# A change to a kernel

A Trainium2 kernel in Tile. Each change is traced through the code before it is run; then its result is given, and at the end why.

## The inputs

From the reference program:

~~~python
kernel_name = 'mk_conv_attn_hybrid_d2_conv_nchw128_a59702'
def setup_inputs(seed: int = 0):
    np.random.seed(seed)
    _w = jnp.asarray
    def _rec_inputs():
        import jax
        import jax.numpy as jnp
        _gk = jax.random.key(seed)
        x = -0.0006537 + 1.001 * jax.random.normal(jax.random.fold_in(_gk, 1), (8, 128, 48, 48), jnp.float32)
        return x
    x = _rec_inputs()
    def _L0_conv_setup():
        import jax, jax.numpy as jnp
        import numpy as np
        EMB = 16
        def _pos_table(side_len, d=EMB):
            pe = np.array([[p / np.power(10000.0, 2 * (j // 2) / d) for j in range(d)] if p != 0 else np.zeros(d) for p in range(side_len)])
            pe[1:, 0::2] = np.sin(pe[1:, 0::2])
            pe[1:, 1::2] = np.cos(pe[1:, 1::2])
            return jnp.asarray(pe, dtype=jnp.float32)
        def _pos_embeddings(side_len, d=EMB):
            t = _pos_table(side_len, d).reshape(d, side_len)
            px = jnp.broadcast_to(t[:, :, None], (d, side_len, side_len))
            py = jnp.broadcast_to(t[:, None, :], (d, side_len, side_len))
            return jnp.concatenate([px, py], axis=0)
        key = jax.random.key(seed)
        ks = jax.random.split(key, 7)
        B, C, S = (8, 128, 48)
        K = V = 128
        Cin = C + 2 * EMB
        sc = 0.02
        return {'x': jax.random.normal(ks[0], (B, C, S, S), dtype=jnp.float32), 'Wq': jax.random.normal(ks[1], (K, Cin), dtype=jnp.float32) * sc, 'bq': jax.random.normal(ks[2], (K,), dtype=jnp.float32) * sc, 'Wk': jax.random.normal(ks[3], (K, Cin), dtype=jnp.float32) * sc, 'bk': jax.random.normal(ks[4], (K,), dtype=jnp.float32) * sc, 'Wv': jax.random.normal(ks[5], (V, Cin), dtype=jnp.float32) * sc, 'bv': jax.random.normal(ks[6], (V,), dtype=jnp.float32) * sc}
    _L0_conv_all = _L0_conv_setup()
    _L0_conv_in = {k: v for k, v in _L0_conv_all.items() if k in ('Wq', 'bq', 'Wk', 'bk', 'Wv', 'bv', )}
    del _L0_conv_all
    def _L1_attn_setup():
        import jax, jax.numpy as jnp
        import numpy as np
        TEMPERATURE = 1.0
        key = jax.random.key(seed)
        x = jax.random.normal(key, (4, 4096, 128), dtype=jnp.float32)
        return {'x': x}
    _L1_attn_all = _L1_attn_setup()
    _L1_attn_in = {k: v for k, v in _L1_attn_all.items() if k in ()}
    del _L1_attn_all
    def _L1_ffn_setup():
        import jax, jax.numpy as jnp
        import numpy as np
        BN_EPS = 1e-05
        key = jax.random.key(seed)
        k1, k2, k3 = jax.random.split(key, 3)
        B, T, I, H = (64, 2048, 128, 128)
        x = jax.random.normal(k1, (B, T, I), dtype=jnp.float32)
        W = jax.random.normal(k2, (H, I), dtype=jnp.float32) * (1.0 / np.sqrt(I))
        V = jnp.linalg.qr(jax.random.normal(k3, (H, H), dtype=jnp.float32))[0]
        gamma = jnp.ones((H,), dtype=jnp.float32)
        beta = jnp.zeros((H,), dtype=jnp.float32)
        return {'x': x, 'W': W, 'V': V, 'gamma': gamma, 'beta': beta}
    _L1_ffn_all = _L1_ffn_setup()
    _L1_ffn_in = {k: v for k, v in _L1_ffn_all.items() if k in ('W', 'V', 'gamma', 'beta', )}
    del _L1_ffn_all
    return {
        "x": x,
        "L0_conv_Wq": _L0_conv_in["Wq"],
        "L0_conv_bq": _L0_conv_in["bq"],
        "L0_conv_Wk": _L0_conv_in["Wk"],
        "L0_conv_bk": _L0_conv_in["bk"],
        "L0_conv_Wv": _L0_conv_in["Wv"],
        "L0_conv_bv": _L0_conv_in["bv"],
        "L1_ffn_W": _L1_ffn_in["W"],
        "L1_ffn_V": _L1_ffn_in["V"],
        "L1_ffn_gamma": _L1_ffn_in["gamma"],
        "L1_ffn_beta": _L1_ffn_in["beta"],
    }
~~~

## The kernel

This version passes the check below. Parts that the changes do not touch are left out, as marked.

~~~python
import math
from collections import deque
from contextlib import ExitStack
from functools import partial
import numpy as np
import concourse.bass as bass
import concourse.tile as tile
from concourse import mybir
from concourse.bass import ds, ts
from concourse.masks import make_identity
from concourse._compat import with_exitstack
F32 = mybir.dt.float32
AF = mybir.ActivationFunctionType
ALU = mybir.AluOpType
AX = mybir.AxisListType
PSUM = bass.MemoryType.PSUM
DRAM = bass.MemoryType.DRAM
EMB = 16
NPE = 2 * EMB
GROUPS = 32
MASKED = -10000.0
SEGS = 96
SEG_GROUPS = 3
# ... lines 24 to 37 left out
    py = np.broadcast_to(t[:, None, :], (EMB, side, side))
# ... lines 39 to 41 left out
def general_path(ctx: ExitStack, tc: tile.TileContext, x, wq, bq, wk, bk, wv, bv, w_ffn, v_ffn, gamma, beta, pe, out):
    nc = tc.nc
    B, C, H, W = x.shape
    N = H * W
    P = 128
# ... lines 47 to 49 left out
    QC = 384
    NQ = N // QC
    QB = QC // P
    SCALE = 1.0 / math.sqrt(P)
    x_v = x.rearrange("b c h w -> b c (h w)")
    cpool = ctx.enter_context(tc.tile_pool(name="const", bufs=1))
    dpool = ctx.enter_context(tc.tile_pool(name="dram", bufs=1, space=DRAM))
    xs = cpool.tile([P, N, B], F32, tag="xs", name="xs")
    t2_d = dpool.tile([P, B, N], F32, tag="t2_d", name="t2_d")
    ident = cpool.tile([P, P], F32, tag="ident", name="ident")
# ... lines 60 to 64 left out
    stats = cpool.tile([P, B * NQ, 6], F32, tag="stats", name="stats")
    w1 = cpool.tile([P, P], F32, tag="w1", name="w1")
    w1T = cpool.tile([P, P], F32, tag="w1T", name="w1T")
    vT_f = cpool.tile([P, P], F32, tag="vT_f", name="vT_f")
    nc.scalar.dma_start(w1, w_ffn)
    gb = cpool.tile([P, 2], F32, tag="gb", name="gb")
# ... lines 71 to 77 left out
    with ExitStack() as actx:
        apool = actx.enter_context(tc.tile_pool(name="aconst", bufs=1))
        big = actx.enter_context(tc.tile_pool(name="big", bufs=1))
        big2 = actx.enter_context(tc.tile_pool(name="big2", bufs=2))
# ... lines 82 to 84 left out
        work = actx.enter_context(tc.tile_pool(name="work", bufs=2))
        small = actx.enter_context(tc.tile_pool(name="small", bufs=3))
# ... lines 87 to 91 left out
        def psum_t(name):
            return ps_t.tile([P, CH], F32, tag="t", name=name)
# ... lines 94 to 96 left out
        def load_x(b):
            xbuf[b] = big2.tile([P, N], F32, tag="x", name=f"x_{b}")
            for h in range(2):
                nc.sync.dma_start(xbuf[b][:, ts(h, N // 2)], x_v[b, :, ts(h, N // 2)])
        load_x(0)
        pe_sb = apool.tile([NPE + 1, N], F32, tag="pe", name="pe_sb")
# ... lines 103 to 140 left out
        tp = psum_t("tp_ffn")
# ... lines 142 to 151 left out
        def group_norm(b):
            xt = xbuf[b]
            c = {}
            def part1():
                st = small.tile([P, NQ, 6], F32, tag="gn_st", name=f"gn_st_{b}")
# ... lines 157 to 172 left out
            def part3():
                tp = psum_t(f"gn_v_{b}")
                nc.tensor.matmul(tp[:, 0:1], grp, c["e"], start=True, stop=True)
                rs = small.tile([P, 1], F32, tag="gn_rs", name=f"gn_rs_{b}")
                rsqrt(small, rs, tp[:, 0:1], 1e-5, "gn")
                c["rs"] = rs
            def part4():
                xn = big2.tile([P, N], F32, tag="xhat", name=f"xn_{b}")
# ... lines 181 to 183 left out
        def project(b):
            xn = xnbuf.pop(b)
# ... lines 186 to 188 left out
            for n0 in range(0, N, CH):
                n = min(CH, N - n0)
                for j, dst, scale in ((0, q, SCALE), (1, k, 1.0), (2, vT, 1.0)):
                    ps = psum_s(f"pj_{b}_{n0}_{j}")
# ... lines 193 to 205 left out
        def causal_attention(b, q, k, vT):
# ... lines 207 to 228 left out
            def exponentials(i, ss, nm):
                cs = small.tile([P, 8], F32, tag="cs", name=f"cs_{b}_{i}")
                ps = []
# ... lines 232 to 240 left out
            def attend(i, ps, cs):
# ... lines 242 to 256 left out
                before = None
                for j in range(len(ch)):
# ... lines 259 to 262 left out
                    before = (j, pT)
# ... lines 264 to 271 left out
                on = work.tile([P, P], F32, tag="on", name=f"on_{b}_{i}")
                nc.vector.tensor_scalar_mul(on, o[:, 0:P], rl)
                return on
            def tail(i, on):
# ... lines 276 to 280 left out
                def tokens():
# ... lines 282 to 284 left out
                    st = small.tile([P, 6], F32, tag="st", name=f"st_{b}_{i}")
# ... lines 286 to 288 left out
                    rs = small.tile([P, 1], F32, tag="rs", name=f"rs_{b}_{i}")
                    rsqrt(small, rs, mv[:, 1:2], 1e-5, "l1")
                    c["mv"], c["rs"] = mv, rs
                def normed():
# ... lines 293 to 299 left out
            before = None
            for i in range(NB):
# ... lines 302 to 307 left out
                before = (i, *exponentials(i, ss, nm))
# ... lines 309 to 313 left out
        def full_attention(b, xhT, xh, done):
            xt = xbuf[b]
            LAG = 2
            def tail(j, o, acc):
# ... lines 318 to 329 left out
                def tokens():
# ... lines 331 to 333 left out
                    x2 = work.tile([P, QC], F32, tag="x2", name=f"x2_{b}_{j}")
                    nc.vector.tensor_copy(x2, tp[:, :QC])
                    mv = small.tile([P, QB, 2], F32, tag="mv2", name=f"mv2_{b}_{j}")
                    for g in range(QB):
                        st = small.tile([P, 6], F32, tag="st2", name=f"st2_{b}_{j}_{g}")
                        nc.vector.bn_stats(st, x2[:, ts(g, P)])
                        nc.vector.bn_aggr(mv[:, g, :], st)
                    rs = small.tile([P, QB], F32, tag="rs2", name=f"rs2_{b}_{j}")
                    rsqrt(small, rs, mv[:, :, 1], 1e-5, "l2")
                    c["x2"], c["mv"], c["rs"] = x2, mv, rs
                def normed():
                    x2 = c["x2"]
# ... lines 346 to 352 left out
                        nc.tensor.transpose(tp[:, ts(g, P)], c["x2"][:, ts(g, P)], ident)
# ... lines 354 to 359 left out
            for j in range(NQ):
                o = psum_o(f"o1_{b}_{j}")
                acc = work.tile([P, QC], F32, tag="acc", name=f"acc_{b}_{j}")
                ps = {}
# ... lines 364 to 391 left out
    LS = N // SEGS
    TS = 8 * LS
    TZ = CH // B
    with ExitStack() as rctx:
        rc = rctx.enter_context(tc.tile_pool(name="rconst", bufs=1))
# ... lines 397 to 433 left out
        for t in range(N):
# ... lines 435 to 447 left out
            if ss == TS - 1:
# ... lines 449 to 452 left out
                g, s0 = divmod(jj * TS // LS, SEGS // SEG_GROUPS)
# ... lines 454 to 457 left out
        self.steps, self.at, self.done = deque(steps), at, 0
class Stream:
    HOP = 0.15
    def __init__(self):
        self.now, self.chains = 0.0, []
        self.free = {"DVE": 0.0, "ACT": 0.0, "POOL": 0.0}
    def spend(self, cost, ready=0.0):
        self.now = max(self.now, ready) + cost
        return self.now
    def then(self, at, ops):
        for engine, us in ops:
            if engine:
                at = max(at + self.HOP, self.free[engine]) + us
# ... lines 471 to 474 left out
    def add(self, steps, after=0.0):
        chain = Chain(steps, self.now + after)
        self.chains.append(chain)
        return chain
# ... lines 479 to 484 left out
        chain.at = self.then(end, ops)
        work()
    def tick(self):
        for _ in range(2):
# ... lines 489 to 492 left out
    def advance(self, chain, done):
        while chain.done < done:
            self.run(chain)
    def finish(self, chain):
        while chain.steps:
            self.run(chain)
        self.now = max(self.now, chain.at)
@with_exitstack
def fast_path(ctx: ExitStack, tc: tile.TileContext, x, pe, w_ffn, out, x_tok, w_qkv, w_pos, v_t, gamma_beta, flag):
    nc = tc.nc
    B, C, H, W = x.shape
    N = H * W
    P = 128
    assert C == P and N % P == 0
    NB = N // P
    CH = 512
    QC = 384
    NQ = N // QC
    QB = QC // P
    SCALE = 1.0 / math.sqrt(P)
    US = 4 / 2400.0
    x_v = x.rearrange("b c h w -> b c (h w)")
    cpool = ctx.enter_context(tc.tile_pool(name="const", bufs=1))
    dpool = ctx.enter_context(tc.tile_pool(name="dram", bufs=1, space=DRAM))
    LS = N // SEGS
    SG = SEGS // SEG_GROUPS
    SJ = QC // LS
    wx = cpool.tile([P, LS, B, SEGS], F32, tag="wx", name="wx")
    t2_d = dpool.tile([SEG_GROUPS, P, LS, B, SG], F32, tag="t2_d", name="t2_d")
    LM = LS - 4
    posb_d = dpool.tile([P, NQ, 3, QC], F32, tag="posb_d", name="posb_d")
    SQ = 32
    R = P // SQ
    ident = cpool.tile([P, P], F32, tag="ident", name="ident")
    make_identity(nc, ident)
# ... lines 528 to 531 left out
    stats = cpool.tile([P, B * NQ, 6], F32, tag="stats", name="stats")
    bound = cpool.tile([P, B], F32, tag="bound", name="bound")
    w1 = cpool.tile([P, P], F32, tag="w1", name="w1")
    w1T = cpool.tile([P, P], F32, tag="w1T", name="w1T")
    vT_f = cpool.tile([P, P], F32, tag="vT_f", name="vT_f")
    gb = cpool.tile([P, 2], F32, tag="gb", name="gb")
# ... lines 538 to 542 left out
    with ExitStack() as actx:
        apool = actx.enter_context(tc.tile_pool(name="aconst", bufs=1))
        big = actx.enter_context(tc.tile_pool(name="big", bufs=1))
        t1p = actx.enter_context(tc.tile_pool(name="t1p", bufs=NQ))
        pp = actx.enter_context(tc.tile_pool(name="pp", bufs=6))
        pbp = actx.enter_context(tc.tile_pool(name="pbp", bufs=2))
        tpool = actx.enter_context(tc.tile_pool(name="tpool", bufs=2))
        gpool = actx.enter_context(tc.tile_pool(name="gpool", bufs=3))
        qp = actx.enter_context(tc.tile_pool(name="qp", bufs=4))
        work = actx.enter_context(tc.tile_pool(name="work", bufs=2))
        work1 = actx.enter_context(tc.tile_pool(name="work1", bufs=1))
        small = actx.enter_context(tc.tile_pool(name="small", bufs=3))
        small2 = actx.enter_context(tc.tile_pool(name="small2", bufs=2))
# ... lines 556 to 560 left out
        def psum_t(name):
            return ps_t.tile([P, CH], F32, tag="t", name=name)
        holders = {}
        def chunk_tile(tag, name, holder=None, steps=0, bufs=2):
            if holder is not None:
                before = holders.setdefault(tag, deque([({}, 0)] * bufs))
                old, n = before.popleft()
                before.append((holder, steps))
                if "chain" in old:
                    st.advance(old["chain"], n)
            return (work if bufs == 2 else work1).tile([P, QC], F32, tag=tag, name=name)
# ... lines 572 to 574 left out
        def load_x(b, pieces=2):
            xbuf[b] = big.tile([P, N], F32, tag="x", name=f"x_{b}")
            for h in range(pieces):
                nc.sync.dma_start(xbuf[b][:, ts(h, N // pieces)], x_v[b, :, ts(h, N // pieces)])
        load_x(0, 3)
# ... lines 580 to 591 left out
        nc.gpsimd.affine_select(
            out=triu, in_=triu, compare_op=ALU.is_ge, fill=0.0, base=0, pattern=[[1, P]], channel_multiplier=-1
        )
        shift = apool.tile([P, 1], F32, tag="shift", name="shift")
        nc.gpsimd.memset(shift, LN_SHIFT)
        wT = apool.tile([P, 3, P], F32, tag="wT", name="wT")
        pe_sb = [gpool.tile([P, N // 2], F32, tag="g", name=f"pe_{h}") for h in range(2)]
        wpT = tpool.tile([P, N // 2], F32, tag="t", name="wpT")[:, : 3 * P].rearrange("p (j c) -> p j c", j=3)
# ... lines 600 to 609 stand in the diff
            nc.vector.tensor_scalar_mul(s, s, 1.0 / P)
            nc.vector.tensor_scalar(w1, w1, s, None, ALU.subtract)
            tp = psum_t("tp_ffn")
            nc.tensor.transpose(tp[:, 0:P], w1, ident)
            nc.vector.tensor_copy(w1T, tp[:, 0:P])
        same = apool.tile([P, R, SQ], F32, tag="same", name="same")
        nc.gpsimd.memset(same, 0.0)
        for r in range(1 - R, R):
            nc.gpsimd.affine_select(
                out=same, in_=same, compare_op=ALU.not_equal, fill=1.0, base=r * SQ, pattern=[[0, R], [-1, SQ]], channel_multiplier=1
            )
        mine = apool.tile([P, NQ - 1, R, QB], F32, tag="mine", name="mine")
        nc.gpsimd.memset(mine, 1.0)
        nc.gpsimd.affine_select(
            out=mine, in_=mine, compare_op=ALU.is_ge, fill=0.0, base=0, pattern=[[0, NQ - 1], [-SQ, R], [0, QB]], channel_multiplier=1
        )
        nc.gpsimd.affine_select(
            out=mine, in_=mine, compare_op=ALU.is_ge, fill=0.0, base=SQ - 1, pattern=[[0, NQ - 1], [SQ, R], [0, QB]], channel_multiplier=-1
        )
        st = Stream()
# ... lines 630 to 633 left out
        def group_norm(b):
            xt = xbuf[b]
            c = {}
            def part1():
                gs = small2.tile([P, NQ, 6], F32, tag="gn_st", name=f"gn_st_{b}")
                for j in range(NQ):
                    nc.vector.bn_stats(gs[:, j, :], xt[:, ts(j, QC)])
# ... lines 641 to 643 left out
            def part2():
                mv = c["mv"]
                tp = psum_t(f"gn_m_{b}")
# ... lines 647 to 652 left out
                nc.vector.scalar_tensor_tensor(e, d, d, mv[:, 1:2], ALU.mult, ALU.add)
                c["mg"], c["e"] = mg, e
            def part3():
                tp = psum_t(f"gn_v_{b}")
                nc.tensor.matmul(tp[:, 0:1], grp, c["e"], start=True, stop=True)
                rs = small.tile([P, 1], F32, tag="gn_rs", name=f"gn_rs_{b}")
                rsqrt(small, rs, tp[:, 0:1], 1e-5, "gn")
# ... lines 660 to 669 stand in the diff
                nc.tensor.matmul(ps[:, :QC], wpT[: NPE + 1, j, :], pe_c, start=True, stop=True)
# ... lines 671 to 694 stand in the diff
                    xn = c["xn"]
                    ps = psum_s(f"pj_{b}_{n}_{j}")
                    if j < 2:
                        nc.tensor.matmul(ps[:, :QC], wT[:, j, :], xn, start=True, stop=True)
                    else:
                        for m in range(0, QC, P):
                            nc.tensor.matmul(ps[:, ds(m, P)], xn[:, ds(m, P)], wT[:, j, :], start=True, stop=True)
                    z = chunk_tile("z", f"z_{b}_{n}_{j}")
                    nc.vector.tensor_add(z, ps[:, :QC], c["pb"][:, j, :])
                    if j == 0:
# ... lines 705 to 723 stand in the diff
            qk = small.tile([P, 2], F32, tag="qk", name=f"qk_{b}")
            nc.vector.tensor_reduce(qk, largest[b], AX.X, ALU.max)
            nc.vector.tensor_mul(bound[:, b : b + 1], qk[:, 0:1], qk[:, 1:2])
        def moments(y, name, tag):
            mv = small.tile([P, QB, 2], F32, tag=f"mv_{tag}", name=f"mv_{name}")
            for g in range(QB):
                s6 = small.tile([P, 6], F32, tag=f"st_{tag}", name=f"st_{name}_{g}")
                nc.vector.bn_stats(s6, y[:, ts(g, P)])
# ... lines 732 to 735 left out
        def root(ve, name, tag):
            rs = small.tile([P, QB], F32, tag=f"rs_{tag}", name=f"rs_{name}")
            nc.gpsimd.tensor_tensor(rs, ve, mhalf, ALU.pow)
            return rs
        def normalize(dst, y, mv, rs):
            for g in range(QB):
                nc.vector.tensor_scalar(dst[:, ts(g, P)], y[:, ts(g, P)], mv[:, g, 0:1], rs[:, g : g + 1], ALU.subtract, ALU.mult)
        def transposed(src, name):
            tp = psum_t(name)
            for g in range(QB):
                nc.tensor.transpose(tp[:, ts(g, P)], src[:, ts(g, P)], ident)
            return tp
        def turned_back(src, name):
            tp = psum_t(name)
            out_ap = tp[:, :QC].rearrange("p (a g r) -> p g a r", a=R, g=QB)
            for g in range(QB):
                nc.tensor.transpose(out_ap[:, g], src[:, ts(g, P)], ident)
            return tp
        def by_block(tile_ap):
            return tile_ap.rearrange("p (g a r) -> p a g r", a=R, g=QB)
# ... lines 756 to 758 left out
        class Causal:
# ... lines 760 to 762 left out
            def items():
                chunks = []
                for j in range(NQ):
                    others, own = list(range(QB * j)), list(range(QB * j, QB * (j + 1)))
                    chunks.append(others[:QB] + own + others[QB:])
# ... lines 768 to 771 left out
            def begin(self, j, m, first):
                b = self.b
                if first:
                    st.finish(projected[b, j])
                    if j + EARLY < NQ:
                        project(b, j + EARLY)
                    if j == NQ - 1:
# ... lines 779 to 781 left out
                nc.tensor.matmul(s[:, off:QC], keys[b][:, ts(m, P)], queries[b, j][:, off:], start=True, stop=True)
                p = pp.tile([P, QC], F32, tag="p", name=f"p_{b}_{j}_{m}")
                nc.scalar.activation(p[:, off:], s[:, off:QC], AF.Exp, scale=SCALE)
                ops = [("ACT", 0.16 + (QC - off) * 0.00085)]
                if m >= QB * j:
                    nc.gpsimd.tensor_mul(p[:, off : off + P], p[:, off : off + P], triu)
                    ops.append(("POOL", 0.5))
                return p, st.then(st.spend((QC - off) * US), ops)
            def product(self, j, m, o, p, ready, first, last):
                b, off = self.b, self.offset(j, m)
                nc.tensor.matmul(o[:, off:QC], vals[b][:, ts(m, P)], p[:, off:], start=first, stop=last)
                st.spend((QC - off) * US, ready)
# ... lines 794 to 796 left out
                if self.sums[j][1] is None:
                    self.whose[j] = {}
                    a = chunk_tile("acc", f"acc_{b}_{j}", self.whose[j], 1)
# ... lines 800 to 806 left out
                st.then(ready, [("DVE", 0.15 + (QC - off) * 0.00105)])
            def after(self, j, o):
                b = self.b
                cols = ts(j, QC)
                acc = self.sums.pop(j)[1]
                c = self.whose.pop(j)
                o_sb = chunk_tile("o", f"oc_{b}_{j}", c, 3)
                nc.scalar.copy(by_block(o_sb), o[:, :QC].rearrange("p (a g r) -> p a g r", a=R, g=QB))
                at = st.then(st.now, [("ACT", 0.5)])
                y = t1p.tile([P, QC], F32, tag="t1t", name=f"t1t_{b}_{j}")
                nc.sync.dma_start(y, x_tok[b, j])
                def turn():
                    ta = chunk_tile("ta", f"ta_{b}_{j}", bufs=1)
                    nc.vector.transpose(ta, acc)
                    c["parts"] = small.tile([P, R * QB], F32, tag="parts", name=f"parts_{b}_{j}")
                    nc.vector.tensor_reduce(c["parts"], ta.rearrange("p (k c) -> p k c", c=SQ), AX.X, ALU.add)
                def sums():
                    tp = psum_t(f"dn_{b}_{j}")
                    k = R * QB
                    nc.tensor.matmul(tp[:, :k], same.rearrange("p a c -> p (a c)"), c["parts"], start=True, stop=True)
                    own = small.tile([P, R, QB], F32, tag="ownc", name=f"ownc_{b}_{j}")
                    nc.vector.tensor_mul(own.rearrange("p a g -> p (a g)"), tp[:, :k], mine[:, 0].rearrange("p a g -> p (a g)"))
                    ri = small.tile([P, QB], F32, tag="ric", name=f"ric_{b}_{j}")
                    nc.vector.tensor_reduce(ri, own.rearrange("p a g -> p g a"), AX.X, ALU.add)
                    nc.vector.reciprocal(ri, ri)
                    c["ri"] = ri
                def residual():
                    to = transposed(o_sb, f"oc_t_{b}_{j}")
                    for g in range(QB):
                        nc.vector.scalar_tensor_tensor(
                            y[:, ts(g, P)], to[:, ts(g, P)], c["ri"][:, g : g + 1], y[:, ts(g, P)], ALU.mult, ALU.add
# ... lines 838 to 840 left out
                def rooted():
                    c["rs"] = root(c["ve"], f"c{b}_{j}", "l1")
                def normed():
                    if j == 0:
                        x_hat[b] = (
                            big.tile([P, NB, P], F32, tag="xhT", name=f"xhT_{b}"), big.tile([P, N], F32, tag="xh", name=f"xh_{b}")
                        )
                    c["y"] = x_hat[b][0][:, QB * j : QB * (j + 1), :].rearrange("p g c -> p (g c)")
                    normalize(c["y"], t1_tok[b, j], c["mv"], c["rs"])
                def back():
                    tp = transposed(c["y"], f"tb_{b}_{j}")
                    nc.scalar.copy(x_hat[b][1][:, cols], tp[:, :QC])
                c["chain"] = normed_chunks[b, j] = st.add([
                    (turn, 0.0, [("DVE", 1.05)]),
                    (sums, 0.15, [("DVE", 0.55)]),
                    (residual, 0.35, [("DVE", 2.6)]),
                    (rooted, 0.0, [("POOL", 0.9)]),
                    (normed, 0.0, [("DVE", 1.1)]),
                    (back, 0.35, [("ACT", 0.5)]),
                ], max(at, st.free["DVE"]) + 0.2 - st.now)
        class Full:
            def __init__(self, b):
# ... lines 863 to 869 stand in the diff
                for j in range(NQ):
                    behind = list(range(j + 1, NQ))
                    ahead = [("direct", QB * n + g) for n in ([0] + behind if j == 0 else behind + [j]) for g in range(QB)]
                    turn = [("turned", i, g) for i in range(j) for g in range(QB)]
                    both = [((k + 0.5) / len(ahead), w) for k, w in enumerate(ahead)]
                    both += [((k + 0.5) / len(turn), w) for k, w in enumerate(turn)]
                    chunks.append([w for _, w in sorted(both, key=lambda e: e[0])])
                return listed(chunks)
            def load(self):
                i, j = self.pairs[len(self.loaded)]
                d, _ = self.stored[i, j]
                g = gpool.tile([P, R, QB, QB, SQ], F32, tag="g", name=f"g_{self.b}_{i}_{j}")
                for r in range(R):
                    nc.sync.dma_start(
                        g[ts(r, SQ)].rearrange("c a j m r -> c a (j m r)"),
# ... lines 885 to 891 stand in the diff
                        self.load()
            def turned(self, j, m, p, ready):
# ... lines 894 to 899 stand in the diff
                    t[:, :, :, g, :].rearrange("p b j r -> p j b r"), p.rearrange("p (j b r) -> p j b r", j=QB, b=R)
# ... lines 901 to 909 stand in the diff
                        self.tsum[j][:, n - j - 1, :], t.rearrange("p b j m r -> p (b j) (m r)"), AX.X, ALU.add
                    )
                    st.then(at, [("DVE", 1.35)])
                    del self.tiles[n]
            def begin(self, j, what, first):
                b = self.b
                if first and j == 0:
                    self.rows = small2.tile([P, NB, NQ], F32, tag="rows", name=f"rows_{b}")
                if j == 0:
                    st.finish(normed_chunks[b, what[1] // QB])
                if first and b + 1 < B:
                    if j == 1:
                        norm_chain[b + 1] = st.add(group_norm(b + 1))
                    if j == NQ - 2:
                        st.finish(norm_chain[b + 1])
                        project(b + 1, 0)
                self.prefetch()
# ... lines 927 to 932 stand in the diff
                xh = x_hat[b][1]
                s = psum_s(f"s1_{b}_{j}_{m}")
                nc.tensor.matmul(s[:, :QC], xh[:, ts(m, P)], xh[:, ts(j, QC)], start=True, stop=True)
                p = pp.tile([P, QC], F32, tag="p", name=f"p1_{b}_{j}_{m}")
                nc.scalar.activation(p, s[:, :QC], AF.Exp, bias=shift, accum_out=self.rows[:, m, j : j + 1])
                return p, st.then(st.spend(QC * US), [("ACT", 0.58)])
            def product(self, j, what, o, p, ready, first, last):
                xhT = x_hat[self.b][0]
                if what[0] == "turned":
                    i, g = what[1:]
                    out_ap = o[:, :QC].rearrange("p (m a r) -> p m a r", m=QB, a=R)
                    nc.tensor.matmul(out_ap, xhT[:, QB * i + g, :], p, start=first, stop=last)
                    if g == QB - 1:
                        self.used += 1
                else:
                    nc.tensor.matmul(o[:, :QC], xhT[:, what[1], :], p, start=first, stop=last)
                    st.then(ready, [("ACT", 0.2)])
                    if what[1] // QB > j:
                        self.turned(j, what[1], p, ready)
                st.spend(QC * US, ready)
            def after(self, j, o):
                b, rows, tsum = self.b, self.rows, self.tsum
                cols = ts(j, QC)
                c = {}
# ... lines 957 to 963 stand in the diff
                    n = NQ - 1 - j
                    if n:
                        tp = psum_t(f"ts_{b}_{j}")
                        k = n * R * QB
                        nc.tensor.matmul(
                            tp[:, :k], same.rearrange("p a c -> p (a c)"), tsum[j][:, :n, :].rearrange("p n k -> p (n k)"),
                            start=True, stop=True,
                        )
                        own = small2.tile([P, NQ - 1, R, QB], F32, tag="own", name=f"own_{b}_{j}")
                        nc.vector.tensor_mul(
                            own[:, :n].rearrange("p n a g -> p (n a g)"), tp[:, :k], mine[:, :n].rearrange("p n a g -> p (n a g)")
                        )
                        more = small.tile([P, QB], F32, tag="more", name=f"more_{b}_{j}")
                        nc.vector.tensor_reduce(more, own[:, :n].rearrange("p n a g -> p g (n a)"), AX.X, ALU.add)
# ... lines 978 to 981 left out
                def residual():
                    tp = transposed(o_sb, f"of_t_{b}_{j}")
                    t2 = chunk_tile("t2", f"t2_{b}_{j}", c, 5 if last else 2, bufs=1)
                    for g in range(QB):
                        nc.vector.scalar_tensor_tensor(
                            t2[:, ts(g, P)], tp[:, ts(g, P)], c["ri"][:, g : g + 1], t1_tok[b, j][:, ts(g, P)], ALU.mult, ALU.add
                        )
# ... lines 989 to 1025 stand in the diff
                def keep(t2c):
                    g, s0 = divmod(j * SJ, SG)
# ... lines 1028 to 1033 stand in the diff
                            nc.sync.dma_start(out[g, :, :n, b, :], self.t2c[:, :n])
                        nc.sync.dma_start(t2_d[g, :, n:, b, :], self.t2c[:, n:])
                def back():
                    tp = turned_back(c["x2"], f"tx_{b}_{j}")
                    c["xc"] = chunk_tile("scale", f"xc_{b}_{j}", bufs=1)
                    nc.scalar.copy(c["xc"], tp[:, :QC])
                def statistics():
                    tp = psum_t(f"wx_{b}_{j}")
                    nc.tensor.matmul(tp[:, :QC], w1T, c["xc"], start=True, stop=True)
                    nc.vector.bn_stats(stats[:, b * NQ + j, :], tp[:, :QC])
# ... lines 1044 to 1049 stand in the diff
                        (normed, 0.0, [("DVE", 1.1)]),
                        (back, 0.35, [("ACT", 0.5)]),
                        (statistics, QC * US, [("DVE", 0.55), ("ACT", 0.85)]),
# ... lines 1053 to 1060 stand in the diff
                c["chain"] = st.add([
                    (sums, 0.15, [("DVE", 0.8)]),
                    (residual, 0.35, [("DVE", 3.2)]),
                    (rooted, 0.0, [("POOL", 0.9)]),
                    *steps,
# ... lines 1066 to 1071 stand in the diff
        st.advance(gn, 2)
        positions(1, 0)
        st.finish(gn)
# ... lines 1075 to 1080 stand in the diff
            part, items = Causal(b), Causal.items()
            if b:
                for k in range(QB):
                    stream.insert(len(stream) - 2 * QB + k + 1, (part, *items[k]))
                items = items[QB:]
            stream += [(part, *i) for i in items]
            part = Full(b)
            stream += [(part, *i) for i in part.items()]
        ready, o = {}, {}
        for n in range(len(stream) + LAG):
            if n < len(stream):
                part, j, what, first, last = stream[n]
                ready[n] = part.begin(j, what, first)
            if n >= LAG:
                part, j, what, first, last = stream[n - LAG]
                if first:
                    o[part, j] = psum_o(f"o_{n}")
                part.product(j, what, o[part, j], *ready.pop(n - LAG), first, last)
                if last:
                    part.after(j, o.pop((part, j)))
            st.tick()
        while st.chains:
            st.run(st.chains[0])
        order.close()
    WARM = 12
    G = SEG_GROUPS
    TZ = 2
    TO = [4] + [2] * (G - 1)
    assert LS * SEGS == N and WARM % TZ == 0 and LS % TO[0] == 0 and SG * B * TZ == CH
    with ExitStack() as rctx:
        rc = rctx.enter_context(tc.tile_pool(name="rconst", bufs=1))
# ... lines 1112 to 1115 left out
        t2s = [rc.tile([P, LS if g else LS - LM, B, SG], F32, tag=f"t2s_{g}", name=f"t2s_{g}") for g in range(G)]
        for l in range(0, LS, 8):
            for g in range(1, G):
                nc.sync.dma_start(t2s[g][:, l : l + 8], t2_d[g, :, l : l + 8])
        nc.sync.dma_start(t2s[0], t2_d[0, :, LM:])
# ... lines 1121 to 1123 left out
        nc.tensor.matmul(pw[0:1, :B], ones[:, 0:1], bound, start=True, stop=True)
        fl = rc.tile([1, 4], F32, tag="fl", name="fl")
        nc.vector.reduce_max(fl[:, 0:1], pw[0:1, :B], AX.X)
        nc.vector.tensor_scalar(fl[:, 1:2], fl[:, 0:1], LOGIT_BOUND / SCALE, None, ALU.is_gt)
        zs = [deque() for _ in range(G)]
        banks = [deque() for _ in range(G)]
        for t in range(-WARM, -WARM + 2 * TZ, TZ):
            for g in range(G):
                z = ps_z[g].tile([P, TZ, B, SG], F32, tag="z", name=f"z_{g}_{t}")
                nc.tensor.matmul(z.rearrange("p t b s -> p (t b s)"), zero[:, :P], zero, start=True, stop=True)
                banks[g].append(z)
        mv = rc.tile([P, 2], F32, tag="bn_mv", name="bn_mv")
        nc.vector.bn_aggr(mv, stats)
        a = rc.tile([P, 1], F32, tag="bn_a", name="bn_a")
        rsqrt(rc, a, mv[:, 1:2], 1e-5, "bn")
        nc.vector.tensor_mul(a, a, gb[:, 0:1])
        c = rc.tile([P, 1], F32, tag="bn_c", name="bn_c")
        nc.vector.tensor_mul(c, mv[:, 0:1], a)
        nc.vector.tensor_sub(c, gb[:, 1:2], c)
        def inputs(g, t):
            z = banks[g].popleft() if banks[g] else ps_z[g].tile([P, TZ, B, SG], F32, tag="z", name=f"z_{g}_{t}")
            s0 = g * SG
            if t >= 0:
                nc.vector.tensor_scalar(z, wx[:, t : t + TZ, :, s0 : s0 + SG], a, c, ALU.mult, ALU.add)
            else:
                before = wx[:, LS + t : LS + t + TZ]
                if g:
                    nc.vector.tensor_scalar(z, before[:, :, :, s0 - 1 : s0 + SG - 1], a, c, ALU.mult, ALU.add)
                else:
                    nc.vector.tensor_scalar(z[:, :, :, 1:], before[:, :, :, : SG - 1], a, c, ALU.mult, ALU.add)
                    nc.vector.tensor_scalar(z[:, :, :, 0:1], before[:, :, :, 0:1], a, c, ALU.mult, ALU.add)
            return z
        prev, warm, y = [], [], [None] * G
        for g in range(G):
            y0 = rc.tile([P, B, SG], F32, tag=f"y0_{g}", name=f"y0_{g}")
            nc.gpsimd.memset(y0, 0.5)
            prev.append(y0)
            warm.append(rc.tile([P, B, SG], F32, tag=f"warm_{g}", name=f"warm_{g}"))
            zs[g].append(inputs(g, -WARM))
        d = rc.tile([P, G, B, SG], F32, tag="d", name="d")
        dm = rc.tile([P, G], F32, tag="dm", name="dm")
        def seams(g):
            n = SG if g < G - 1 else SG - 1
            nc.vector.tensor_sub(d[:, g, :, : SG - 1], prev[g][:, :, : SG - 1], warm[g][:, :, 1:])
            if n == SG:
                nc.vector.tensor_sub(d[:, g, :, SG - 1 :], prev[g][:, :, SG - 1 :], warm[g + 1][:, :, 0:1])
            nc.vector.tensor_reduce(dm[:, g : g + 1], d[:, g, :, :n], AX.XY, ALU.max, apply_absolute_value=True)
        for t in range(-WARM, LS):
            s = t % TZ
            for g in range(G):
                if s == 0 and t + TZ < LS:
                    zs[g].append(inputs(g, t + TZ))
                so = t % TO[g]
                if so == 0:
                    y[g] = rst[g].tile([P, TO[g], B, SG], F32, tag="y", name=f"y_{g}_{t}")
# ... lines 1179 to 1202 left out
def conv_attn_hybrid_kernel(ctx: ExitStack, tc: tile.TileContext, args, laid):
# ... lines 1204 to 1206 left out
    x, w_ffn, pe, out = (args[i] for i in (0, 7, 11, 12))
# ... lines 1208 to 1215 left out
def kernel(**inputs):
# ... lines 1217 to 1220 left out
    for name in _INS:
        a = np.ascontiguousarray(inputs[name])
        arrays[f"in_{name}_dram"] = a
        args.append(nc.dram_tensor(f"in_{name}_dram", a.shape, mybir.dt.from_np(a.dtype), kind="ExternalInput").ap())
    shape = arrays["in_x_dram"].shape
    args.append(nc.inline_tensor(position_rows(shape[2]), name="position_rows").ap())
    B, C, H, W = shape
# ... lines 1228 to 1236 left out
    for name, a in more.items():
        arrays[f"in_{name}_dram"] = a = np.ascontiguousarray(a)
        laid.append(nc.dram_tensor(f"in_{name}_dram", a.shape, mybir.dt.from_np(a.dtype), kind="ExternalInput").ap())
    G, L = SEG_GROUPS, H * W // SEGS
    args.append(nc.dram_tensor("out_0_dram", (G, C, L, B, SEGS // G), F32, kind="ExternalOutput").ap())
# ... lines 1242 to 1245 left out
~~~

## The check

Each version is built for the chip and then run in the instruction-level simulator with its race detector on. The run must end, and the outputs must be finite and agree with the reference within bounds. A version can fail by a data race, a semaphore race, a deadlock, NaN or inf, wrong values, a read of memory that it has not written, or a refusal by the build. The simulator fills memory that was never written with NaN and refuses most reads of bytes that still belong to an earlier tile. Tile gives a tile its slot at its first write; tiles of one tag take their slots in the order in which the code first writes them, while other ready work may be reordered; a deadlock over slots is found when the kernel is built.

## Change 1, to the kernel above

~~~diff
--- before.py
+++ after.py
@@ -600,10 +600,10 @@
         nc.scalar.dma_start(wpT[: NPE + 1], w_pos)
         nc.scalar.dma_start(pe_sb[0][: NPE + 1, :], pe[:, : N // 2])
         nc.scalar.dma_start(wT, w_qkv)
-        nc.scalar.dma_start(pe_sb[1][: NPE + 1, :], pe[:, N // 2 :])
-        nc.scalar.dma_start(w1, w_ffn)
-        nc.scalar.dma_start(vT_f, v_t)
-        nc.scalar.dma_start(gb, gamma_beta)
+        nc.sync.dma_start(pe_sb[1][: NPE + 1, :], pe[:, N // 2 :])
+        nc.sync.dma_start(w1, w_ffn)
+        nc.sync.dma_start(vT_f, v_t)
+        nc.sync.dma_start(gb, gamma_beta)
         def ffn_weights():
             s = small.tile([P, 1], F32, tag="gn_d", name="w_sum")
             nc.vector.tensor_reduce(s, w1, AX.X, ALU.add)
@@ -660,10 +660,13 @@
                 norm_of[b] = c["mg"], rs
             return [(part1, 0.0, [("DVE", 3.6)]), (part2, 0.15, [("DVE", 0.6)]), (part3, 0.15, [("DVE", 0.15), ("POOL", 0.9)])]
         keys, vals, queries, largest, projected = {}, {}, {}, {}, {}
-        pos = {}
+        pos, pos_loads, made = {}, {}, {}
         def positions(n, j):
             if j == 0:
-                pos[0, n] = pbp.tile([P, 3, QC], F32, tag="pb", name=f"pb_0_{n}")
+                if n < 2:
+                    pos[0, n] = made[n] = pbp.tile([P, 3, QC], F32, tag="pb", name=f"pb_0_{n}")
+                else:
+                    made[n] = tpool.tile([P, 3 * QC], F32, tag="t", name=f"pb_0_{n}").rearrange("p (j c) -> p j c", j=3)
             pe_c = pe_sb[n // (NQ // 2)][: NPE + 1, ts(n % (NQ // 2), QC)]
             ps = psum_s(f"pb_{n}_{j}")
             if j < 2:
@@ -671,24 +674,32 @@
             else:
                 for m in range(0, QC, P):
                     nc.tensor.matmul(ps[:, ds(m, P)], pe_c[:, ds(m, P)], wpT[: NPE + 1, j, :], start=True, stop=True)
-            nc.scalar.copy(pos[0, n][:, j, :], ps[:, :QC])
+            nc.scalar.copy(made[n][:, j, :], ps[:, :QC])
             if j == 2:
-                nc.sync.dma_start(posb_d[:, n], pos[0, n])
+                nc.sync.dma_start(posb_d[:, n], made[n])
         def load_positions(b, n):
-            if 0 < b < B:
+            def f():
+                if b == 0:
+                    st.advance(making, 3 * (n - 1))
                 pos[b, n] = pbp.tile([P, 3, QC], F32, tag="pb", name=f"pb_{b}_{n}")
                 nc.sync.dma_start(pos[b, n], posb_d[:, n])
+            if b < B:
+                pos_loads[b, n] = st.add([(f, 0.0, [])], st.free["DVE"] - st.now)
         def project(b, n):
             cols = ts(n, QC)
             c = {}
             def normed():
+                if n > 1:
+                    st.finish(projected[b, n - 2])
+                if (b, n) in pos_loads:
+                    st.finish(pos_loads[b, n])
                 c["pb"] = pos.pop((b, n))
                 if n == 0:
                     keys[b] = big.tile([P, N], F32, tag="k", name=f"k_{b}")
                     vals[b] = big.tile([P, N], F32, tag="vT", name=f"vT_{b}")
                     largest[b] = small2.tile([P, 2, NQ], F32, tag="largest", name=f"largest_{b}")
                 mg, rs = norm_of[b]
-                c["xn"] = chunk_tile("xn", f"xn_{b}_{n}", c, 4 + len(own))
+                c["xn"] = chunk_tile("xn", f"xn_{b}_{n}", c, 4)
                 nc.vector.tensor_scalar(c["xn"], xbuf[b][:, cols], mg, rs, ALU.subtract, ALU.mult)
             def part(j):
                 def f():
@@ -705,19 +716,19 @@
                         queries[b, n] = qp.tile([P, QC], F32, tag="q", name=f"q_{b}_{n}")
                     dst = (queries[b, n], keys[b][:, cols], vals[b][:, cols])[j]
                     nc.vector.scalar_tensor_tensor(dst, z, 0.01, z, ALU.mult, ALU.max)
-                    if j < 2:
-                        nc.vector.tensor_reduce(
-                            largest[b][:, j, n : n + 1], dst, AX.X, ALU.max, apply_absolute_value=True
-                        )
-                    else:
+                    c[j] = dst
+                    if j == 2:
+                        for i in range(2):
+                            nc.vector.tensor_reduce(
+                                largest[b][:, i, n : n + 1], c[i], AX.X, ALU.max, apply_absolute_value=True
+                            )
                         load_positions(*divmod(b * NQ + n + 2, NQ))
                         if n + 1 < EARLY:
                             project(b, n + 1)
                         if n == NQ - 1 and b + 1 < B:
-                            load_x(b + 1)
+                            st.add([(partial(load_x, b + 1), 0.0, [])], 5.0)
                 return f
-            own = [] if (b, n) in pos or b else [(partial(positions, n, j), QC * US, [("ACT", 0.5)]) for j in range(3)]
-            steps = own + [(normed, 0.0, [("DVE", 0.75)])]
+            steps = [(normed, 0.0, [("DVE", 0.75)])]
             steps += [(part(j), QC * US, [("DVE", 0.0 if j < 2 else 4.5)]) for j in range(3)]
             c["chain"] = projected[b, n] = st.add(steps)
         def bounds(b):
@@ -863,7 +874,7 @@
                 self.b = b
                 self.tsum, self.tiles, self.stored, self.loaded = {}, {}, {}, {}
                 self.pairs = [(i, j) for j in range(NQ) for i in range(j)]
-                self.used = 0
+                self.used, self.to_store = 0, deque()
             @staticmethod
             def items():
                 chunks = []
@@ -885,7 +896,14 @@
                         d.rearrange("(a c) b f -> b c a f", a=R)[r],
                     )
                 self.loaded[i, j] = g
+            def store(self):
+                j, n, t, at = self.to_store.popleft()
+                d = dpool.tile([P, R, QB * QB * SQ], F32, tag=f"e_{j}_{n}", name=f"e_{self.b}_{j}_{n}")
+                nc.sync.dma_start(d, t.rearrange("p b j m r -> p b (j m r)"))
+                self.stored[j, n] = d, max(at, st.now)
             def prefetch(self):
+                while self.to_store and self.to_store[0][3] <= st.now:
+                    self.store()
                 n = len(self.loaded)
                 if n < len(self.pairs) and n < self.used + 3 and self.pairs[n] in self.stored:
                     if self.stored[self.pairs[n]][1] + 6.0 <= st.now:
@@ -894,6 +912,8 @@
                 b = self.b
                 n, g = divmod(m, QB)
                 if g == 0:
+                    if len(self.to_store) > 1:
+                        self.store()
                     self.tiles[n] = tpool.tile([P, R, QB, QB, SQ], F32, tag="t", name=f"t_{b}_{j}_{n}")
                 t = self.tiles[n]
                 nc.vector.transpose(
@@ -901,9 +921,7 @@
                 )
                 at = st.then(ready, [("DVE", 0.57)])
                 if g == QB - 1:
-                    d = dpool.tile([P, R, QB * QB * SQ], F32, tag=f"e_{j}_{n}", name=f"e_{b}_{j}_{n}")
-                    nc.sync.dma_start(d, t.rearrange("p b j m r -> p b (j m r)"))
-                    self.stored[j, n] = d, at
+                    self.to_store.append((j, n, t, at))
                     if j not in self.tsum:
                         self.tsum[j] = small2.tile([P, NQ - 1, R * QB], F32, tag="tsum", name=f"tsum_{b}_{j}")
                     nc.vector.tensor_reduce(
@@ -927,6 +945,8 @@
                 if what[0] == "turned":
                     i, g = what[1:]
                     while (i, j) not in self.loaded:
+                        while self.pairs[len(self.loaded)] not in self.stored:
+                            self.store()
                         self.load()
                     return self.loaded[i, j][:, :, g, :, :].rearrange("p a m r -> p m a r"), 0.0
                 m = what[1]
@@ -957,7 +977,7 @@
                 o_sb = chunk_tile("o", f"of_{b}_{j}", c, 2)
                 nc.scalar.copy(o_sb, o[:, :QC])
                 at = st.then(st.now, [("ACT", 0.5)])
-                last = b == B - 1 and j == NQ - 1
+                last = b == B - 1 and j >= NQ - 2
                 def sums():
                     dn = small.tile([P, QB], F32, tag="dn", name=f"dn_{b}_{j}")
                     nc.vector.tensor_reduce(dn, rows[:, QB * j : QB * (j + 1), : j + 1], AX.X, ALU.add)
@@ -989,37 +1009,37 @@
                     c["t2"] = t2
                     c["mv"], c["ve"] = moments(t2, f"f{b}_{j}", "l2")
                     if not last:
-                        c["tt"] = chunk_tile("turn", f"tt_{b}_{j}", c, 3, bufs=1)
+                        c["tt"] = chunk_tile("turn", f"tt_{b}_{j}", c, 4, bufs=1)
                         nc.vector.transpose(
                             c["tt"].rearrange("p (k g r) -> p g k r", k=R, g=QB), t2.rearrange("p (g k c) -> p g k c", g=QB, k=R)
                         )
                 def rooted():
                     c["rs"] = root(c["ve"], f"f{b}_{j}", "l2")
-                    if not last:
-                        c["t2_d"] = dpool.tile([P, QC], F32, tag=f"t2m_{j % 2}", name=f"t2m_{b}_{j}")
-                        d = c["t2_d"].rearrange("(k c) (a f) -> a c k f", c=SQ, a=R)
-                        for r in range(R):
-                            nc.sync.dma_start(d[r], c["tt"][ts(r, SQ)].rearrange("c (k f) -> c k f", k=R))
                 def spread():
-                    c["rs_d"] = dpool.tile([1, QC], F32, tag=f"rs_{j % 2}", name=f"rs_{b}_{j}")
-                    d = c["rs_d"].rearrange("o (a g r) -> (o g) a r", a=R, g=QB)
-                    for g in range(QB):
-                        nc.sync.dma_start(d[g], c["rs"][:, g : g + 1])
+                    c["rs_d"] = dpool.tile([QB, P], F32, tag=f"rs_{j % 2}", name=f"rs_{b}_{j}")
+                    nc.sync.dma_start(c["rs_d"].rearrange("g p -> p g"), c["rs"])
+                    c["t2_d"] = dpool.tile([P, QC], F32, tag=f"t2m_{j % 2}", name=f"t2m_{b}_{j}")
+                    d = c["t2_d"].rearrange("(k c) (a f) -> a c k f", c=SQ, a=R)
+                    for r in range(R):
+                        nc.sync.dma_start(d[r], c["tt"][ts(r, SQ)].rearrange("c (k f) -> c k f", k=R))
                 def fetch():
-                    c["t2x"] = chunk_tile("t2x", f"t2x_{b}_{j}", c, 6, bufs=1)
+                    c["t2x"] = chunk_tile("t2x", f"t2x_{b}_{j}", c, 7, bufs=1)
                     nc.sync.dma_start(c["t2x"], c["t2_d"])
-                    c["scale"] = chunk_tile("scale", f"scale_{b}_{j}", c, 7, bufs=1)
-                    nc.sync.dma_start(c["scale"], c["rs_d"][0].partition_broadcast(P))
+                    c["scale"] = chunk_tile("scale", f"scale_{b}_{j}", c, 6, bufs=1)
+                    nc.sync.dma_start(c["scale"], c["rs_d"].rearrange("g p -> (g p)").partition_broadcast(P))
                 def product():
                     keep(c["t2x"])
                     st.then(st.now, [("ACT", 0.85)])
                     tp = psum_t(f"wx_{b}_{j}")
                     nc.tensor.matmul(tp[:, :QC], w1T, c["t2x"], start=True, stop=True)
-                    w = c["scale"]
-                    nc.vector.tensor_mul(w, tp[:, :QC], w)
-                    nc.vector.bn_stats(stats[:, b * NQ + j, :], w)
+                    nc.vector.tensor_mul(
+                        c["t2x"].rearrange("p (a g r) -> p a g r", a=R, g=QB),
+                        tp[:, :QC].rearrange("p (a g r) -> p a g r", a=R, g=QB), by_block(c["scale"]),
+                    )
+                    nc.vector.bn_stats(stats[:, b * NQ + j, :], c["t2x"])
                 def stored():
-                    nc.scalar.copy(wx[:, :, b, ts(j, SJ)], c["scale"].rearrange("p (s l) -> p l s", l=LS))
+                    store()
+                    nc.scalar.copy(wx[:, :, b, ts(j, SJ)], c["t2x"].rearrange("p (s l) -> p l s", l=LS))
                 def normed():
                     c["x2"] = chunk_tile("t2x", f"x2_{b}_{j}", bufs=1)
                     normalize(c["x2"], c["t2"], c["mv"], c["rs"])
@@ -1028,6 +1048,8 @@
                     if s0 == 0:
                         self.t2c = work1.tile([P, LS, SG], F32, tag="t2c", name=f"t2c_{b}_{g}")
                     nc.scalar.copy(self.t2c[:, :, ds(s0, SJ)], t2c.rearrange("p (s l) -> p l s", l=LS))
+                def store():
+                    g, s0 = divmod(j * SJ, SG)
                     if s0 + SJ == SG:
                         n = 0 if g else LM
                         if n:
@@ -1044,6 +1066,7 @@
                     nc.scalar.copy(wx[:, :, b, ts(j, SJ)], tp[:, :QC].rearrange("p (s l) -> p l s", l=LS))
                 def keep_last():
                     keep(turned_back(c["t2"], f"tk_{b}_{j}")[:, :QC])
+                    store()
                 if last:
                     steps = [
                         (keep_last, 0.35, [("ACT", 0.5)]),
@@ -1053,8 +1076,8 @@
                     ]
                 else:
                     steps = [
-                        (spread, 0.0, [("", 3.2)]),
-                        (fetch, 0.0, [("", 3.2)]),
+                        (spread, 0.0, [("", 10.0)]),
+                        (fetch, 0.0, [("", 9.0)]),
                         (product, QC * US, [("DVE", 1.0)]),
                         (stored, 0.0, [("ACT", 0.85)]),
                     ]
@@ -1066,6 +1089,9 @@
                 ], max(at, st.free["DVE"]) + 0.2 - st.now)
         norm_chain = {}
         st.add([(ffn_weights, 0.3, [("DVE", 0.5)])], 30.0)
+        for i in range(12):
+            tp = psum_t(f"idle_{i}")
+            nc.tensor.matmul(tp[:, :P], ident, ident, start=True, stop=True)
         for j in range(3):
             positions(0, j)
         gn = st.add(group_norm(0))
@@ -1075,6 +1101,7 @@
         for j in range(1, 3):
             positions(1, j)
         project(0, 0)
+        making = st.add([(partial(positions, n, j), QC * US, [("ACT", 0.5)]) for n in range(2, NQ) for j in range(3)], 6.0)
         LAG = 3
         stream = []
         for b in range(B):
~~~

### Trace

1. The diff, hunk by hunk.
   - Four setup loads move from the scalar queue to sync.
   - `positions` for n >= 2 writes `made[n]` in `tpool` tag "t". `load_positions` becomes a chain step and also serves b = 0.
   - `project` loses its `own` steps and the "xn" count becomes 4. Both `largest` reductions move into part 2. `load_x` becomes a chain step.
   - `Full` gains `to_store` and `store`, used in `prefetch`, `turned` and `begin`.
   - `last` becomes `j >= NQ - 2`.
   - `spread` takes the t2 stores. The counts change: "turn" 4, "t2x" 7, "scale" 6. `product` writes into t2x, and `stored` calls the new `store()`.
   - The spread/fetch delays grow to 10.0 and 9.0.
   - Twelve idle matmuls and the chain `making` are added.

2. Moved loads and idle matmuls. The destinations and sources are unchanged, and sync can issue plain DMAs. Each idle matmul writes 128 fp32 columns of one `psum_t` bank from `ident`, which `make_identity` filled. Nothing reads those tiles. This closes.

3. Does tag "t" (two slots) block with `wpT` alive? NQ = 2304/384 = 6. `wpT` keeps one slot, and made[2]..made[5] need the other in turn. Each ends with `nc.sync.dma_start(posb_d[:, n], made[n])`, which precedes the next tile in code. Slots come from a free pool. The size is 3*384 = 1152 floats, equal to R*QB*QB*SQ = 4*3*3*32 = 1152. It closes.

4. Is `posb_d[:, n]` written before its b = 0 load? `st.advance(making, 3 * (n - 1))` gives 3 steps for n=2, 6 for n=3 and 12 for n=5, exactly the steps ending in that n's store. The load for n+2 is queued in part 2 of chunk n, after all reads of pos[0, n], so the two "pb" slots suffice. `normed` finishes projected[n-2], which registered the load, and then the load itself. n = 0, 1 come from the direct calls. This closes.

5. `project` counts. The steps are normed and three parts, 4 in all, matching "xn". c[0] (`queries`) and c[1] (`keys`) are written by parts 0 and 1 before part 2 reduces them. `load_x(b+1)` is due 5 us later, while `group_norm(b+1)` evaluates `xbuf[b+1]` only in Full chunk 1, after 18 direct items of chunk 0. It closes on the time model.

6. Deferred stores. Tiles fill one n at a time. At g == 0, two pending entries cause one `store()`, leaving one pending plus the new tile: two slots. A forced load in `begin` stores until its pair is present. Pair (j-1, j) is filled by the first three direct items of chunk j-1, long before chunk j reads it. All 15 pairs get loaded, so `to_store` is empty at the end. This closes.

7. Tail counts for an ordinary chunk: sums 1, residual 2, rooted 3, spread 4, fetch 5, product 6, stored 7. The last reader of "turn" is spread (4), of scale product (6), of t2x stored (7). The counts match. Between ordinary chunks, `fetch` of j advances chunk j-1 to 7, so t2x and `self.t2c` are handed over in order.

8. What hands them over from ordinary chunk 3 to last chunk 4 at b = 7? `last` is now true for j = 4. Its tail is sums, residual, rooted, keep_last, normed, back, statistics. It never calls `fetch`. `c["x2"] = chunk_tile("t2x", f"x2_{b}_{j}", bufs=1)` passes no holder, so nothing is advanced. "xc" in tag "scale" has no holder either. The "t2" request advances chunk 3 only to 2. Only estimated time separates the two tails.

9. The estimate. Let after(3) run at T. QC*US = 384*4/2400 = 0.64. Chunk 4 has 6 direct items (0.64 in begin, 0.64 in product) and 12 turned items (0.64). That is 7.7 + 7.7 = 15.4, plus about 1.1 of tail PE work, so after(4) falls near T+16.6.
   - Chunk 3: sums, residual and rooted (0.8, 3.2, 0.9 plus hops and tick delays) bring spread to about T+8.5 to T+9. Adding 10.0 puts fetch near T+19, and adding 9.0 puts product near T+28.5.
   - Chunk 4: the same three steps from T+16.6 bring keep_last near T+25, normed near T+26.4 and back near T+28.

   The selection lines of `tick` are left out. With steps run when due, keep_last and normed of chunk 4 precede product of chunk 3, and back is close to it.

10. In the old code only chunk 5 was last and the delays were 3.2 + 3.2. Chunk 4's product was then due about 14 us after its end, and chunk 5's keep_last past 20 us, and the closing `while st.chains` loop runs the older chain first, so order held. The 19 us delay and the earlier `last` together remove that margin.

11. Consequence for slots. x2_7_4 asks for the slot while readers of t2x_7_3, among them the matmul and copy in `product`, come later in code. Back of chunk 4 then takes a `psum_t` tile ahead of wx_7_3, and its transposes wait for x2_7_4. That waits for the release of t2x_7_3, and its matmul needs wx_7_3, first written after back's PSUM tile of the same tag. "scale" has the same shape: xc_7_4 needs scale_7_3 released, and `tensor_mul` of chunk 3 is its reader. This is a cycle when back comes first in code.

12. If product and stored of chunk 3 slip in between keep_last and normed, the slots resolve. Then `self.t2c` fails. SJ = 16 and SG = 32, so chunk 4 has s0 = 0 and keep_last replaces `self.t2c`. Chunk 3 (s0 = 16) then copies into the new tile, and its `store()` sends segments 0..15 of group 1 with chunk 4's data. The output would be finite but wrong for b = 7.

13. Weighing. Steps 2 to 7 close. The 3-to-4 handover has no ordering line, and the model's times put it the wrong way round. The slot cycle would be met first, at build. If the order falls in the narrow window of step 12, wrong values follow. The hidden `tick` lines leave some chance of a pass. The forecast is a deadlock over slots, with wrong values as the runner-up.

Verdict before the run: it deadlocks (chance of passing: 27 in 100).

### Result

The version deadlocked.

~~~text
DeadlockException: Deadlock detected!
Tile x2_7_4_13975 (needed by I-13976, InstTensorScalarPtr from kernel.py::753) is waiting for a slot of tag 't2x' of pool 'work1' (bufs=1); all of that tag's slots are held by t2x_7_3_13917.
If the tiles on a line above must be live at the same time, raise bufs= for their tag or give some of them another tag.
  line 1269, in kernel: with tile.TileContext(nc) as tc:
~~~

## Trying a fix

Steps 8 and 11 found it: x2_7_4, requested with no holder, waits for the single 't2x' slot that t2x_7_3 holds. A repair that keeps chunk 4 `last` and the one shared `self.t2c` must finish chunk 3's seven steps before chunk 4's keep_last, which replaces self.t2c (step 12); ordering normed alone would be too late.

~~~diff
--- before.py
+++ after.py
@@ -1042,5 +1042,4 @@
                     nc.scalar.copy(wx[:, :, b, ts(j, SJ)], c["t2x"].rearrange("p (s l) -> p l s", l=LS))
                 def normed():
-                    c["x2"] = chunk_tile("t2x", f"x2_{b}_{j}", bufs=1)
                     normalize(c["x2"], c["t2"], c["mv"], c["rs"])
                 def keep(t2c):
@@ -1066,4 +1065,5 @@
                     nc.scalar.copy(wx[:, :, b, ts(j, SJ)], tp[:, :QC].rearrange("p (s l) -> p l s", l=LS))
                 def keep_last():
+                    c["x2"] = chunk_tile("t2x", f"x2_{b}_{j}", c, 7, bufs=1)
                     keep(turned_back(c["t2"], f"tk_{b}_{j}")[:, :QC])
                     store()
~~~

The request in keep_last now advances chunk 3 through stored, so its t2x, scale and t2c readers precede chunk 4's writes. Count 7 also puts chunk 4's statistics before chunk 5's keep_last, which orders xc. The x2 tile still takes its slot at its write in normed. The nested steps take PSUM tiles before keep_last takes its own. Remaining risks are the left-out run and tick lines, and a second fault that the build stop hid. Chance of passing: 83 in 100.

The patched version passed the check.

The pass confirms that ordering chunk 3's tail ahead of chunk 4's `keep_last` ends the deadlock in the check; the patched version was not run on a chip. It cures the fault and keeps the longer delays and the earlier `last`. The try's sentence that the request in `keep_last` advances chunk 3 holds only if chunk 3's `fetch` has asked for "t2x" before it; otherwise the request takes chunk 2's holder from the queue. That order still comes from the estimate (T+19 against T+25 in step 9), and no printed line forces it. No run tested the chunk 4 to 5 order or the `self.t2c` hazard alone.

## Why change 1 failed

The statement of Tile under the check decides it: a tile takes its slot at its first write, so in a tag of one slot the readers of the old tile must be able to run before the new write. Before the change the requests without a holder were there too. Only chunk 5 was `last`, and the closing `while st.chains: st.run(st.chains[0])` ran chunk 4's older chain to its end before chunk 5's.

On a chip. The build stops while the instructions are being ordered, so no program exists and nothing reaches a chip.

The trace in hindsight. The forecast was right. Steps 8 and 9 decided it: no holder on x2, and a 19 us delay that puts chunk 3's `product` behind chunk 4's `normed`.

Step 6 is false where it says a pair is "filled by the first three direct items of chunk j-1". For pair (0, 1) chunk 0 starts with `[0] + behind`, so the fourth to sixth direct items fill it; its conclusion stands.

Steps 9 and 10 rested on the left-out lines of `tick`, and so did the order of `back` before `product` in step 11. The result settles which "t2x" tile waits for which, not the PSUM link.

Step 12's second fault, `self.t2c` replaced too early, was not seen in a run. The patched version avoids it as long as chunk 3's `fetch` comes before chunk 4's `keep_last`.

To carry over. When a change lengthens the delays of deferred steps or moves the point where one tail form follows another, check every tag whose slots both forms share, and every shared handle such as `self.t2c`, for a line that forces the earlier tail's readers out first, since estimated times force no such order.
